# A change to a kernel

A Trainium2 kernel in raw Bass. Each change is traced through the code before it is run; then its result is given, and at the end why.

## The inputs

From the reference program:

~~~python
kernel_name = 'mk_gnn_preln_d2_gnn_r32_39b532'
~~~

The reference program's inputs, by name, type and shape:

~~~text
x: float32 [50000, 256]
src: int32 [25000]
dst: int32 [25000]
edge_attr_10: float32 [25000, 10]
edge_attr_4: float32 [25000, 4]
L0_gnn_w_00_0: float32 [64, 64]
L0_gnn_w_11_0: float32 [64, 64]
L0_gnn_w_01_1: float32 [64, 64]
L0_gnn_w_10_1: float32 [64, 64]
L0_gnn_fc_w1: float32 [10, 64]
L0_gnn_fc_w2: float32 [64, 1]
L1_gnn_W: float32 [8, 256, 32]
L1_gnn_a: float32 [8, 64]
~~~

## The kernel

This version passes the check below. Parts that the changes do not touch are left out, as marked.

~~~python
from contextlib import ExitStack
import numpy as np
import concourse.bass as bass
from concourse import mybir
P = 128
NODES, EDGES, FEAT = 50000, 25000, 256
MUL = 64
HEADS, HID = 8, 32
HIDDEN = 64
TILES = -(-EDGES // P)
EPAD = TILES * P
G = 4
NG = TILES // G
HALF = TILES // 2
GE = G * P
FW = FEAT + HEADS
PAD_NODE = NODES
DUMMY = NODES + 1
DUMMY_TILES = 4 * G
OUT_ROWS = DUMMY + DUMMY_TILES * P
BIG = 1.0e30
EPS = 1e-5
SLOPE = 0.2
LEN_IN = 10
# ... lines 25 to 34 stand in the diff
ALU = mybir.AluOpType
ACT = mybir.ActivationFunctionType
AX_X = mybir.AxisListType.X
F32 = mybir.dt.float32
I32 = mybir.dt.int32
SRC, LAST_ROW, FIRST_ROW, DST, END, START, FROM_PREV, FROM_NEXT = range(8)
def wait_past(eng, sem, value):
    if not isinstance(value, int) or value > 0:
        eng.wait_ge(sem, value)
def wait_apart(eng, ticks, sem, value):
    if not isinstance(value, int) or value > 0:
        eng.wait_ge(sem, value)
        eng.sem_inc(ticks)
def for_groups(eng, depth, body):
    end = (NG - 2) // depth * depth
    for g in range(depth):
        body(g, g, 0)
    with eng.Fori(1, end // depth) as n:
        for slot in range(depth):
            body(n * depth + slot, slot, n)
    for g in range(end, NG):
        body(g, g % depth, g // depth)
def after(slot, n, depth, by=1):
    return (slot + by) % depth, n + (slot + by) // depth
def there(g):
    return not isinstance(g, int) or 0 <= g < NG
def over_heads(ap, g=G):
    return ap.unsqueeze(3).broadcast_to([P, g, HEADS, HID])
def tiles_of(g):
# ... lines 64 to 69 stand in the diff
    PARTS = 4
    PART = EPAD // PARTS
    with ExitStack() as ctx:
        sb = lambda name, shape, dt=F32: ctx.enter_context(nc.sbuf_tensor(f"order_{name}", shape, dt))
        sem = lambda name: ctx.enter_context(nc.semaphore(f"order_{name}"))
        seen = sb("seen", [HALF, 2, 2, P], I32)
        seen_f = sb("seen_f", [HALF, 2, 2, P])
        falls = sb("falls", [HALF, 2 * P])
        fell = sb("fell", [HALF, 1])
        ones = sb("ones", [HALF, 1])
# ... lines 80 to 83 left out
        own_i = sb("own_i", [P, TILES], I32)
        own = sb("own", [P, TILES])
# ... lines 86 to 105 left out
        ctx.enter_context(nc.allow_non_contiguous_dma(reason="single columns of the records, where edges are unsorted"))
        block = ctx.enter_context(nc.Block())
# ... lines 108 to 111 left out
        def _(sp):
            for k in range(2):
                sp.dma_start(seen[:, k], io.dst[k:k + EPAD].rearrange("(h q p) -> q h p", h=2, p=P)).then_inc(seen_in, 16)
            with sp.If(is_unsorted(sp)):
# ... lines 116 to 120 left out
                with sp.Fori(0, TILES) as t:
                    edges = bass.ds(t * P, P)
                    later = bass.ds(t * P + 1, P)
                    sp.dma_start(record[:, 0:1], io.src[edges].unsqueeze(1)).then_inc(record_in, 16)
                    sp.dma_start(record[:, 1:2], io.dst[later].unsqueeze(1)).then_inc(record_in, 16)
# ... lines 126 to 133 left out
                for c in range(LEN_IN):
                    sp.dma_start(io.lens_w[c], whole[:, 6 + c]).then_inc(working, 16)
                for at in (0, EPAD + 1):
                    sp.dma_start(io.dst_w[at:at + 1], io.dst[at:at + 1]).then_inc(working, 16)
                sp.wait_ge(working, 16 * (5 + LEN_IN))
            with sp.Else():
                sp.dma_start(io.src_w, io.src).then_inc(working, 16)
                sp.dma_start(io.dst_w, io.dst).then_inc(working, 16)
                sp.dma_start(io.attr_w, io.attr).then_inc(working, 16)
                sp.dma_start(io.lens_w, io.lens).then_inc(working, 16)
                sp.wait_ge(working, 64)
        @block.gpsimd
        def _(pool):
            pool.memset(ones[:], 1.0).then_inc(lower_made, 1)
            pool.memset(lower[:], 1.0).then_inc(lower_made, 1)
            pool.wait_ge(lower_made, 2)
            pool.affine_select(out=lower[:], in_=lower[:], compare_op=ALU.is_gt, fill=0.0, base=0,
                               pattern=[[-1, P]], channel_multiplier=1).then_inc(lower_made, 1)
            with pool.If(is_unsorted(pool)):
                with pool.Fori(0, TILES) as t:
                    wait_apart(pool, ticks, record_in, t * 64 + 64)
                    wait_apart(pool, ticks, ranked, t + 1)
                    pool.indirect_dma_start(io.table, bass.IndirectOffsetOnAxis(ap=rank[:], axis=0), record[:], None,
                                            bounds_check=EPAD - 1, oob_is_err=True).then_inc(sent, 16)
                pool.wait_ge(sent, 16 * TILES)
                pool.sem_inc(table_full)
            with pool.Else():
                pool.sem_inc(ticks)
        @block.tensor
        def _(pe):
            pe.wait_ge(lower_made, 1)
            pe.wait_ge(checked, 1)
            pe.matmul(io.psum[0:1, 0, 0:1], fell[:], ones[:], start=True, stop=True).then_inc(counted, 1)
        @block.vector
        def _(dve):
# ... lines 169 to 179 left out
            with dve.If(is_unsorted(dve)):
                for c in range(PARTS):
                    dve.wait_ge(part_in, 16 * (c + 1))
                    dve.tensor_scalar(twice[:, c * PART:(c + 1) * PART], part_i[:], 2.0, None, ALU.mult).then_inc(part_used, 1)
                dve.wait_ge(own_in, 16)
                dve.tensor_scalar(own[:], own_i[:], 2.0, None, ALU.mult).then_inc(part_used, 1)
                dve.wait_ge(part_used, PARTS + 1)
                dve.wait_ge(lower_made, 3)
                with dve.Fori(0, TILES) as t:
# ... lines 189 to 194 left out
                    dve.scalar_tensor_tensor(compared[:, 0:P], tile, mine, lower[:], ALU.is_equal, ALU.mult).then_inc(dve_step, 1)
# ... lines 196 to 206 left out
def prepare(nc, io, sh):
    with ExitStack() as ctx:
        sb = lambda name, shape, dt=F32: ctx.enter_context(nc.sbuf_tensor(f"prepare_{name}", shape, dt))
        sem = lambda name: ctx.enter_context(nc.semaphore(f"prepare_{name}"))
        raw_place = sb("raw_place", [HALF, 2, P], I32)
        raw = sb("raw", [HALF, 4, 2, P], I32)
        own = sb("own", [HALF, 2, P])
        prv = sb("prv", [HALF, 2, P])
        nxt = sb("nxt", [HALF, 2, P])
        is_first = sb("is_first", [HALF, 2, P])
        is_last = sb("is_last", [HALF, 2, P])
        first_mask = sb("first_mask", [HALF, 2, P])
        last_mask = sb("last_mask", [HALF, 2, P])
        place = sb("place", [HALF, 2, P])
        dummy_i = sb("dummy_i", [HALF, 2, P], I32)
        dummy = sb("dummy", [HALF, 2, P])
        work = sb("work", [HALF, 2, P])
        ends = sb("ends", [HALF, 2, P])
        starts = sb("starts", [HALF, 2, P])
        cols = sb("cols", [HALF, 8, 2, P])
        one = sb("one", [HALF, 2, 1])
# ... lines 228 to 242 stand in the diff
        masks_made = sem("masks_made")
        cols_made = sem("cols_made")
        cols_turned = sem("cols_turned")
        hidden_in = sem("hidden_in")
        hidden_done = sem("hidden_done")
        factor_in = sem("factor_in")
        factor_used = sem("factor_used")
        block = ctx.enter_context(nc.Block())
        ps = sh.psum
        @block.sync
        def _(sp):
            for k, shift in enumerate((None, 0, 1, 2)):
# ... lines 255 to 295 stand in the diff
        def _(dve):
            steps = [0]
            def chain(ins):
# ... lines 299 to 305 stand in the diff
            dve.wait_ge(edges_in, 80)
            dve.tensor_copy(cols[:, SRC], raw[:, 0]).then_inc(dve_step, 1)
            dve.tensor_copy(prv[:], raw[:, 1]).then_inc(dve_step, 1)
            dve.tensor_copy(own[:], raw[:, 2]).then_inc(dve_step, 1)
            steps[0] += 3
            chain(dve.tensor_copy(nxt[:], raw[:, 3]))
            dve.tensor_tensor(is_first[:], own[:], prv[:], ALU.not_equal).then_inc(dve_step, 1)
            dve.tensor_scalar(cols[:, DST], own[:], float(NODES - 1), None, ALU.min).then_inc(dve_step, 1)
# ... lines 314 to 316 left out
            dve.tensor_scalar(first_mask[:], is_first[:], -BIG, None, ALU.mult).then_inc(masks_made, 1)
            dve.tensor_scalar(last_mask[:], is_last[:], -BIG, None, ALU.mult).then_inc(masks_made, 1)
            chain(dve.tensor_tensor(work[:], own[:], dummy[:], ALU.subtract))
            chain(dve.tensor_tensor(work[:], work[:], is_last[:], ALU.mult))
            chain(dve.tensor_tensor(cols[:, LAST_ROW], work[:], dummy[:], ALU.add))
            chain(dve.tensor_tensor(work[:], own[:], dummy[:], ALU.subtract))
            chain(dve.tensor_tensor(work[:], work[:], is_first[:], ALU.mult))
            chain(dve.tensor_tensor(cols[:, FIRST_ROW], work[:], dummy[:], ALU.add))
            chain(dve.tensor_scalar(work[:], is_last[:], -999.0, 999.0, ALU.mult, ALU.add))
# ... lines 326 to 329 left out
            chain(dve.scalar_tensor_tensor(work[:], place[:], 1.0, is_first[:], ALU.add, ALU.mult))
# ... lines 331 to 334 left out
            chain(dve.tensor_copy(cols[:, END], ends[:]))
            chain(dve.tensor_copy(cols[:, START], starts[:]))
            for col, flag, near, into, at in ((FROM_PREV, is_first, 0, ends, P - 1), (FROM_NEXT, is_last, P - 1, starts, 0)):
                chain(dve.memset(cols[:, col], -1.0))
                chain(dve.tensor_scalar(one[:], flag[:, :, near:near + 1], -1.0, 1.0, ALU.mult, ALU.add))
# ... lines 340 to 346 stand in the diff
            for c in range(2):
                wc = sh.w_c[:, c, 0:FEAT].rearrange("p (h d) -> p h d", h=HEADS)
                for k, out in ((0, sh.w_c[:, c, FEAT:FW]), (1, sh.w_dst[:, c])):
                    chain(dve.tensor_tensor(wprod[:], wc, a_all[:, :, k * HID:(k + 1) * HID], ALU.mult))
                    chain(dve.tensor_reduce(out, wprod[:], AX_X, ALU.add))
            for half in range(4):
                dve.wait_ge(cols_turned, half + 1)
                for k in (2 * half, 2 * half + 1):
                    at = k % 2 * TILES
# ... lines 356 to 367 stand in the diff
                    at = (k % 2 * 2 + h) * HALF
# ... lines 369 to 386 stand in the diff
            for_groups(pe, 4, group)
        @block.scalar
        def _(act):
# ... lines 390 to 396 stand in the diff
    ln.depth = depth
    sb = lambda name, shape, dt=F32: ctx.enter_context(nc.sbuf_tensor(f"{phase}_{name}", shape, dt))
    sem = lambda name: ctx.enter_context(nc.semaphore(f"{phase}_{name}"))
    ln.rows = sb("rows", [P, depth, G, FEAT])
    ln.parts = sb("parts", [P, depth, G, 6])
# ... lines 402 to 420 left out
def gather_rows(pool, ln, table, index_slot, slot, tiles=range(G)):
    for u in tiles:
        pool.indirect_dma_start(ln.rows[:, slot, u], None, table,
                                bass.IndirectOffsetOnAxis(ap=index_slot[:, u:u + 1], axis=0),
                                bounds_check=ln.bound, oob_is_err=False).then_inc(ln.rows_in[slot], 16)
def statistics(dve, ln, j, slot, n, by_act=False):
    dve.wait_ge(ln.rows_in[slot], n * 16 * G + 16 * G)
    for u in range(G):
        last = dve.bn_stats(ln.parts[:, slot, u], ln.rows[:, slot, u])
    last.then_inc(ln.parts_done, 1)
    dve.wait_ge(ln.parts_done, j + 1)
    dve.memset(ln.spare[:], 0.0)
    for u in range(G):
        last = dve.bn_aggr(ln.mean_var[:, slot, u], ln.parts[:, slot, u])
    last.then_inc(ln.mean_done, 1)
# ... lines 436 to 440 left out
def relu(dve, ln, slot):
    for u in range(G):
        last = dve.tensor_scalar(ln.rows[:, slot, u], ln.rows[:, slot, u], ln.mean_var[:, slot, u, 0:1], 0.0,
                                 ALU.subtract, ALU.max)
    last.then_inc(ln.relu_done, 1)
def relu_by_act(act, ln, j, slot):
    act.wait_ge(ln.var_ready, j + 1)
    for u in range(G):
        last = act.activation(ln.rows[:, slot, u], ln.rows[:, slot, u], ACT.Relu, bias=ln.minus_mean[:, slot, u:u + 1])
    last.then_inc(ln.relu_done, 1)
def load_exp_and_ln(nc, act):
    act.add_instruction(mybir.InstLoadActFuncSet(name=nc.get_next_instruction_name(), act_func_set_id=EXP_LN_SET, ins=[], outs=[]))
def guess_inverse_std(act, ln, j, slot):
# ... lines 454 to 458 left out
    act.activation(ln.guess[:, slot], ln.log_var[:], ACT.Exp, scale=-0.5).then_inc(ln.guess_ready, 1)
def inverse_std(dve, ln, j, slot):
    dve.wait_ge(ln.guess_ready, j + 1)
    wait_past(dve, ln.rstd_ready, j)
    dve.scalar_tensor_tensor(ln.factor[:], ln.var_eps[:, slot], -0.5, ln.guess[:, slot], ALU.mult, ALU.mult).then_inc(ln.newton_step, 1)
    dve.wait_ge(ln.newton_step, j * 2 + 1)
    dve.tensor_tensor(ln.factor[:], ln.factor[:], ln.guess[:, slot], ALU.mult).then_inc(ln.newton_step, 1)
    dve.wait_ge(ln.newton_step, j * 2 + 2)
    dve.scalar_tensor_tensor(ln.rstd[:, slot], ln.factor[:], 1.5, ln.guess[:, slot], ALU.add, ALU.mult).then_inc(ln.rstd_ready, 1)
def layer0(nc, io, sh):
    D = 4
    UW = 4 * P
    with ExitStack() as ctx:
        sb = lambda name, shape, dt=F32: ctx.enter_context(nc.sbuf_tensor(f"layer0_{name}", shape, dt))
        sem = lambda name: ctx.enter_context(nc.semaphore(f"layer0_{name}"))
        ln = start_stats(ctx, nc, D, "layer0")
# ... lines 475 to 481 left out
        msg = sb("msg", [P, D, G, FEAT])
# ... lines 483 to 489 left out
        sum_done = sem("sum_done")
        sum_out = sem("sum_out")
        msg_done = sem("msg_done")
        msg_out = sem("msg_out")
        ticks = sem("ticks")
# ... lines 495 to 500 stand in the diff
            out_bound = pool.to_reg(OUT_ROWS - 1)
            def take_sources(g, slot):
                wait_apart(pool, ticks, prod_ready, g - D + 1)
                pool.tensor_copy(src_slot[:, slot], sh.index[SRC][:, tiles_of(g)]).then_inc(src_copied, 1)
                wait_apart(pool, ticks, src_copied, g + 1)
            def take_targets(g, slot, n):
                wait_apart(pool, ticks, scattered[slot], n * 16 * G)
                pool.tensor_copy(dst_slot[:, slot], sh.index[LAST_ROW][:, tiles_of(g)]).then_inc(dst_copied, 1)
                wait_apart(pool, ticks, dst_copied, g + 1)
            def scatter(g, slot, u):
                wait_apart(pool, ticks, msg_out, g * G + u + 1)
                pool.indirect_dma_start(io.nodes, bass.IndirectOffsetOnAxis(ap=dst_slot[:, slot, u:u + 1], axis=0),
# ... lines 513 to 538 stand in the diff
        def _(dve):
            def products(g, slot, q):
                inverse_std(dve, ln, g, slot)
                dve.wait_ge(ln.relu_done, g + 1)
                wait_past(dve, msg_done, (g - 1) * G)
                dve.wait_ge(ln.rstd_ready, g + 1)
                dve.tensor_tensor(scaled[:, q], sh.coef[:, tiles_of(g)],
                                  ln.rstd[:, slot].unsqueeze(2).broadcast_to([P, G, 4]), ALU.mult).then_inc(scaled_done, 1)
                for k, col in enumerate((END, FROM_PREV)):
                    dve.tensor_tensor(sel[:, q, k], sh.iota[:].unsqueeze(1).broadcast_to([P, G, P]),
                                      sh.index[col][:, tiles_of(g)].unsqueeze(2).broadcast_to([P, G, P]), ALU.is_equal)
                dve.wait_ge(scaled_done, g + 1)
                s0 = ln.rows[:, slot, :, 0:MUL]
                s1 = ln.rows[:, slot, :, MUL:FEAT].rearrange("p g (i m) -> p g i m", m=3)
# ... lines 553 to 556 left out
                dve.tensor_tensor(by_part[:], s1, c1.unsqueeze(2).broadcast_to([P, G, MUL, 3]), ALU.mult).then_inc(parts_made, 1)
                dve.tensor_tensor(out[:, :, 0:MUL], s0, c0.broadcast_to([P, G, MUL]), ALU.mult)
                dve.tensor_tensor(mixed[:, :, :, 0], s0.unsqueeze(2).broadcast_to([P, G, 3, MUL]),
                                  c1.unsqueeze(3).broadcast_to([P, G, 3, MUL]), ALU.mult)
                dve.tensor_tensor(mixed[:, :, :, 1], s1.rearrange("p g i m -> p g m i"),
                                  c0.unsqueeze(3).broadcast_to([P, G, 3, MUL]), ALU.mult)
                dve.wait_ge(parts_made, g + 1)
                dve.tensor_reduce(out[:, :, MUL:P], by_part[:], AX_X, ALU.add).then_inc(prod_ready, 1)
            def group(g, slot, n):
                if there(g + 1):
                    statistics(dve, ln, g + 1, *after(slot, n, D))
                    relu(dve, ln, (slot + 1) % D)
                products(g, slot, slot % 2)
# ... lines 570 to 573 left out
        def _(pe):
            def sum_runs(g, q, u):
# ... lines 576 to 579 left out
                for c in range(UW // P):
                    last = pe.matmul(acc[u % 2][:, c * P:(c + 1) * P], prod[:, q, u, c * P:(c + 1) * P],
                                     sel[:, q, 0, u], start=(c == 0), stop=True, skip_group_check=True)
                last.then_inc(sum_done, 1)
# ... lines 584 to 599 left out
            def group(g, slot, n):
                for u in range(G):
                    if u < G - 1:
                        sum_runs(g, slot % 2, u + 1)
                    elif there(g + 1):
                        sum_runs(g + 1, (slot + 1) % 2, 0)
                    messages(g, slot, u)
# ... lines 607 to 609 left out
        def _(act):
            load_exp_and_ln(nc, act)
            def sums_out(g, u):
                k = g * G + u
                act.wait_ge(sum_done, k + 1)
                wait_past(act, msg_done, k - 1)
                act.activation(summed[:, u % 2], acc[u % 2], ACT.Copy).then_inc(sum_out, 1)
            def group(g, slot, n):
                for u in range(G):
                    if u < G - 1:
                        sums_out(g, u + 1)
                    elif there(g + 1):
                        sums_out(g + 1, 0)
                    if u == 0:
                        wait_past(act, scattered[slot], n * 16 * G)
                    act.wait_ge(msg_done, g * G + u + 1)
                    act.activation(msg[:, slot, u], ps[:, 4 + u % 2, 0:FEAT], ACT.Copy).then_inc(msg_out, 1)
                    if u == 2 and there(g + 2):
                        guess_inverse_std(act, ln, g + 2, (slot + 2) % D)
            for g in range(2):
                guess_inverse_std(act, ln, g, g)
            sums_out(0, 0)
            for_groups(act, D, group)
def project(nc, io, sh):
    D = 4
    with ExitStack() as ctx:
        sb = lambda name, shape, dt=F32: ctx.enter_context(nc.sbuf_tensor(f"project_{name}", shape, dt))
        sem = lambda name: ctx.enter_context(nc.semaphore(f"project_{name}"))
# ... lines 638 to 654 left out
        block = ctx.enter_context(nc.Block())
        ps = sh.psum
        @block.sync
        def _(sp):
            def load_mask(g, slot):
                wait_apart(sp, ticks, top_done, g - D + 1)
                sp.dma_start(mask[:, slot], io.first_mask[edges_of(g)].partition_broadcast(HEADS)).then_inc(mask_in[slot], 16)
            def group(g, slot, n):
                if there(g + 2):
                    load_mask(g + 2, (slot + 2) % D)
                wait_apart(sp, ticks, wh_out, (g + 1) * G)
                sp.dma_start(io.wh[edges_of(g)].rearrange("(u p) f -> p u f", p=P), wh[:, slot]).then_inc(wh_stored[slot], 16)
                wait_apart(sp, ticks, top_done, g + 1)
                sp.dma_start(io.top[:, edges_of(g)], top[:, slot]).then_inc(top_stored[slot], 16)
            for g in range(2):
                load_mask(g, g)
            for_groups(sp, D, group)
            for slot in range(D):
                sp.wait_ge(wh_stored[slot], 16 * len(range(slot, NG, D)))
                sp.wait_ge(top_stored[slot], 16 * len(range(slot, NG, D)))
        @block.gpsimd
        def _(pool):
            ln.bound = pool.to_reg(NODES - 1)
            def gather(g, slot):
                wait_apart(pool, ticks, turn_done, (g - D + 1) * G)
                pool.tensor_copy(src_slot[:, slot], sh.index[SRC][:, tiles_of(g)]).then_inc(src_copied, 1)
                wait_apart(pool, ticks, src_copied, g + 1)
                gather_rows(pool, ln, io.nodes, src_slot[:, slot], slot)
            def group(g, slot, n):
                if there(g + 3):
                    gather(g + 3, (slot + 3) % D)
            for g in range(3):
                gather(g, g)
            for_groups(pool, D, group)
        @block.vector
        def _(dve):
            def running_max(g, slot, n):
                dve.wait_ge(score_turned, (g + 1) * G)
                dve.wait_ge(mask_in[slot], n * 16 + 16)
                wait_past(dve, top_stored[slot], n * 16)
                if isinstance(g, int) and g == 0:
                    initial = -BIG
                else:
                    dve.wait_ge(top_done, g)
                    initial = top[:, (slot + D - 1) % D, GE - 1:GE]
                dve.tensor_tensor_scan(top[:, slot], mask[:, slot], ps[0:HEADS, 6 + slot % 2], initial,
                                       ALU.add, ALU.max).then_inc(top_done, 1)
            def group(g, slot, n):
                if there(g + 2):
                    statistics(dve, ln, g + 2, *after(slot, n, D, 2))
                    relu(dve, ln, (slot + 2) % D)
                if there(g + 1):
                    wait_past(dve, wh_out, (g - 2) * G)
                    inverse_std(dve, ln, g + 1, (slot + 1) % D)
                if there(g - 1):
                    running_max(g - 1, *after(slot, n - 1, D, D - 1))
            for g in range(2):
                statistics(dve, ln, g, g, 0)
                relu(dve, ln, g)
            inverse_std(dve, ln, 0, 0)
            for_groups(dve, D, group)
            running_max(NG - 1, (NG - 1) % D, (NG - 1) // D)
        @block.tensor
        def _(pe):
            def turn(g, slot, u):
# ... lines 720 to 722 left out
                for c in range(2):
                    last = pe.transpose(ps[:, u % 2, c * P:(c + 1) * P], ln.rows[:, slot, u, c * P:(c + 1) * P], sh.ident[:])
                last.then_inc(turn_done, 1)
            def product(g, slot, u):
# ... lines 727 to 729 left out
                for c in range(2):
                    last = pe.matmul(ps[:, 2 + u % 2, 0:FW], turned[:, u % 2, c * P:(c + 1) * P], sh.w_c[:, c],
                                     start=(c == 0), stop=(c == 1))
                last.then_inc(wh_done, 1)
            def turn_score(g, slot, u):
# ... lines 735 to 737 left out
                pe.transpose(ps[0:HEADS, 6 + slot % 2, u * P:(u + 1) * P], wh[:, slot, u, FEAT:FW],
                             sh.ident[:]).then_inc(score_turned, 1)
            def group(g, slot, n):
                for u in range(G):
                    if u < G - 1:
                        turn(g, slot, u + 1)
                    elif there(g + 1):
                        turn(g + 1, (slot + 1) % D, 0)
                    product(g, slot, u)
                    if u:
                        turn_score(g, slot, u - 1)
                    elif there(g - 1):
                        turn_score(g - 1, (slot + D - 1) % D, G - 1)
# ... lines 751 to 754 left out
        def _(act):
            load_exp_and_ln(nc, act)
            def rows_out(g, u):
                k = g * G + u
                act.wait_ge(turn_done, k + 1)
                wait_past(act, wh_done, k - 1)
                act.activation(turned[:, u % 2], ps[:, u % 2, 0:2 * P], ACT.Copy).then_inc(turn_out, 1)
            def group(g, slot, n):
                for u in range(G):
                    if u < G - 1:
                        rows_out(g, u + 1)
                    elif there(g + 1):
                        rows_out(g + 1, 0)
                    if u == 0:
                        act.wait_ge(ln.rstd_ready, g + 1)
                        wait_past(act, wh_stored[slot], n * 16)
                        wait_past(act, score_turned, (g - D + 1) * G)
                    act.wait_ge(wh_done, g * G + u + 1)
                    act.activation(wh[:, slot, u], ps[:, 2 + u % 2, 0:FW], ACT.Copy,
                                   scale=ln.rstd[:, slot, u:u + 1]).then_inc(wh_out, 1)
                    if u == 1 and there(g + 2):
                        guess_inverse_std(act, ln, g + 2, (slot + 2) % D)
            for g in range(2):
                guess_inverse_std(act, ln, g, g)
            rows_out(0, 0)
            for_groups(act, D, group)
def layer1(nc, io, sh):
    D = 4
    with ExitStack() as ctx:
        sb = lambda name, shape, dt=F32: ctx.enter_context(nc.sbuf_tensor(f"layer1_{name}", shape, dt))
        sem = lambda name: ctx.enter_context(nc.semaphore(f"layer1_{name}"))
# ... lines 786 to 823 left out
        block = ctx.enter_context(nc.Block())
        ps = sh.psum
# ... lines 826 to 829 left out
        def _(sp):
            def load(j, slot):
                wait_apart(sp, ticks, weighted_ready, j - D + 1)
                edges = edges_of(group_of(j))
                sp.dma_start(mask[:, slot], io.last_mask[edges].partition_broadcast(HEADS)).then_inc(tops_in[slot], 16)
                sp.dma_start(top[:, slot], io.top[:, edges]).then_inc(tops_in[slot], 16)
                sp.dma_start(wh[:, slot], io.wh[edges].rearrange("(u p) f -> p u f", p=P)).then_inc(wh_in[slot], 16)
            def group(j, slot, n):
                if there(j + 3):
                    load(j + 3, (slot + 3) % D)
            for j in range(3):
                load(j, j)
            for_groups(sp, D, group)
        @block.gpsimd
        def _(pool):
            ln.bound = pool.to_reg(NODES - 1)
            out_bound = pool.to_reg(OUT_ROWS - 1)
            def take_targets(j, slot):
                wait_apart(pool, ticks, turn_done, (j - D + 1) * G)
                pool.tensor_copy(dst_slot[:, slot], sh.index[DST][:, tiles_of(group_of(j))]).then_inc(dst_copied, 1)
                wait_apart(pool, ticks, dst_copied, j + 1)
            def take_firsts(j, slot, n):
                wait_apart(pool, ticks, scattered[slot], n * 16 * G)
                pool.tensor_copy(out_slot[:, slot], sh.index[FIRST_ROW][:, tiles_of(group_of(j))]).then_inc(out_copied, 1)
                wait_apart(pool, ticks, out_copied, j + 1)
                wait_apart(pool, ticks, result_ready, j + 1)
            def scatter(slot, u):
                pool.indirect_dma_start(io.nodes, bass.IndirectOffsetOnAxis(ap=out_slot[:, slot, u:u + 1], axis=0),
                                        result[:, slot, u], None, bounds_check=out_bound,
                                        compute_op=ALU.add).then_inc(scattered[slot], 16)
            def group(j, slot, n):
                near, back = (slot + 3) % D, (slot + 1) % D
                behind = there(j - 3)
                if there(j + 3):
                    take_targets(j + 3, near)
                for v in range(G):
                    if there(j + 3):
                        gather_rows(pool, ln, io.nodes, dst_slot[:, near], near, (v,))
                    if behind:
                        if v == 0:
                            take_firsts(j - 3, *after(slot, n - 1, D, 1))
                        scatter(back, G - 1 - v)
# ... lines 872 to 880 left out
            for slot in range(D):
                pool.wait_ge(scattered[slot], 16 * G * len(range(slot, NG, D)))
        @block.vector
        def _(dve):
# ... lines 885 to 895 left out
            def logits(j, slot, n):
# ... lines 897 to 900 left out
                dve.tensor_tensor(dst_score[:], scores[slot % 2][:, :, 0:HEADS],
                                  ln.rstd[:, slot].unsqueeze(2).broadcast_to([P, G, HEADS]), ALU.mult).then_inc(score_step, 1)
# ... lines 903 to 907 left out
                dve.scalar_tensor_tensor(leaky[:], logit[:], SLOPE, logit[:], ALU.mult, ALU.max).then_inc(score_step, 1)
# ... lines 909 to 911 left out
            def selections(j, q):
                wait_apart(dve, ticks, total_done, (j - 1) * G)
                for k, col in enumerate((START, FROM_NEXT)):
                    last = dve.tensor_tensor(sel[:, q, k], sh.iota[:].unsqueeze(1).broadcast_to([P, G, P]),
                                             sh.index[col][:, tiles_of(group_of(j))].unsqueeze(2).broadcast_to([P, G, P]),
                                             ALU.is_equal)
                last.then_inc(sel_ready, 1)
            def weigh(j, slot):
                dve.wait_ge(exp_done, j + 1)
                out = weighted[:, slot % 2]
                dve.tensor_tensor(out[:, :, 0:FEAT].rearrange("p g (h d) -> p g h d", h=HEADS),
                                  wh[:, slot, :, 0:FEAT].rearrange("p g (h d) -> p g h d", h=HEADS),
                                  over_heads(out[:, :, FEAT:FW]), ALU.mult).then_inc(weighted_ready, 1)
            def quotients(j, slot, n):
                dve.wait_ge(total_out, (j + 1) * G)
                dve.tensor_scalar(denom[:], total[:, slot, :, FEAT:FW], 1e-30, None, ALU.max).then_inc(result_step, 1)
# ... lines 928 to 931 left out
                dve.tensor_tensor(result[:, slot].rearrange("p g (h d) -> p g h d", h=HEADS),
                                  total[:, slot, :, 0:FEAT].rearrange("p g (h d) -> p g h d", h=HEADS),
                                  over_heads(inv[:]), ALU.mult).then_inc(result_ready, 1)
            def group(j, slot, n):
                logits(j, slot, n)
                if there(j - 2):
                    quotients(j - 2, *after(slot, n - 1, D, 2))
                selections(j, slot % 2)
                if there(j + 2):
                    prepare_group(j + 2, *after(slot, n, D, 2))
                weigh(j, slot)
# ... lines 943 to 948 left out
        def _(pe):
            def turn(j, slot, v):
# ... lines 951 to 954 left out
                for c in range(2):
                    last = pe.transpose(ps[:, v % 2, c * P:(c + 1) * P], ln.rows[:, slot, u, c * P:(c + 1) * P], sh.ident[:])
                last.then_inc(turn_done, 1)
            def score(j, slot, v):
# ... lines 959 to 966 left out
                pe.transpose(scores[slot % 2][:, u, HEADS:2 * HEADS], run_top[:, slot, u * P:(u + 1) * P],
                             sh.ident[0:HEADS, 0:HEADS]).then_inc(scored, 1)
# ... lines 969 to 976 left out
            def add_next(j, slot, v):
# ... lines 978 to 984 left out
                pe.matmul(ps[:, 4 + v % 2, 0:FW], sel[:, slot % 2, 1, u], before, start=False, stop=True).then_inc(total_done, 1)
# ... lines 986 to 997 left out
            def group(j, slot, n):
                step(j, slot, there(j - 1), there(j + 1))
            step(-1, D - 1, False, True)
            for_groups(pe, D, group)
            step(NG, NG % D, True, False)
        @block.scalar
        def _(act):
            load_exp_and_ln(nc, act)
            def rows_out(j, v):
# ... lines 1007 to 1009 left out
                act.activation(turned[:, v % 2], ps[:, v % 2, 0:2 * P], ACT.Copy).then_inc(turn_out, 1)
            def sums_out(j, slot, v):
# ... lines 1012 to 1014 left out
                act.activation(total[:, slot, G - 1 - v], ps[:, 4 + v % 2, 0:FW], ACT.Copy).then_inc(total_out, 1)
            def exponentials(j, q):
                act.wait_ge(below_ready, j + 1)
                wait_past(act, total_done, (j - 1) * G)
                act.activation(weighted[:, q, :, FEAT:FW], below[:, q], ACT.Exp).then_inc(exp_done, 1)
            def step(j, slot, sums, turns):
                if turns:
                    rows_out(j + 1, 0)
                for v in range(G):
                    if turns and v < G - 1:
                        rows_out(j + 1, v + 1)
                    if sums:
                        sums_out(j - 1, (slot + D - 1) % D, v)
                    if v == 1 and there(j):
# ... lines 1029 to 1035 stand in the diff
            for j in range(2):
                relu_by_act(act, ln, j, j)
                guess_inverse_std(act, ln, j, j)
            step(-1, D - 1, False, True)
            for_groups(act, D, group)
            step(NG, NG % D, True, False)
INPUTS = (("x", (NODES, FEAT), F32), ("src", (EPAD,), I32), ("dst", (EPAD + 2,), I32), ("spare_rows", (HALF, 2, P), I32),
          ("attr", (P, TILES, 4), F32),
          ("lens", (LEN_IN, EPAD), F32), ("attr_rows", (EPAD, 4), F32), ("lens_rows", (EPAD, LEN_IN), F32), ("w_a", (P, MUL), F32), ("w_b", (P, MUL), F32),
          ("fc_w1", (LEN_IN, HIDDEN), F32), ("fc_w2", (HIDDEN, 1), F32), ("w_c", (FEAT, FEAT), F32),
          ("a", (HEADS, 2 * HID), F32))
def build(nc):
    io, sh = Shared(), Shared()
    (io.x, io.src, io.dst, io.spare_rows, io.attr, io.lens, io.attr_rows, io.lens_rows, io.w_a, io.w_b, io.fc_w1,
     io.fc_w2, io.w_c, io.a) = [nc.dram_tensor(name, shape, dt, kind="ExternalInput").ap() for name, shape, dt in INPUTS]
    io.nodes = nc.dram_tensor("nodes", (OUT_ROWS, FEAT), F32, kind="ExternalOutput").ap()
    io.table = nc.dram_tensor("edge_table", (EPAD, RECORD), I32, kind="Internal").ap()
    io.src_w = nc.dram_tensor("src_work", (EPAD,), I32, kind="Internal").ap()
    io.dst_w = nc.dram_tensor("dst_work", (EPAD + 2,), I32, kind="Internal").ap()
    io.attr_w = nc.dram_tensor("attr_work", (P, TILES, 4), F32, kind="Internal").ap()
    io.lens_w = nc.dram_tensor("lens_work", (LEN_IN, EPAD), F32, kind="Internal").ap()
    io.first_mask = nc.dram_tensor("first_mask_rows", (EPAD,), F32, kind="Internal").ap()
    io.last_mask = nc.dram_tensor("last_mask_rows", (EPAD,), F32, kind="Internal").ap()
    io.wh = nc.dram_tensor("wh_rows", (EPAD, FW), F32, kind="Internal").ap()
    io.top = nc.dram_tensor("top_rows", (HEADS, EPAD), F32, kind="Internal").ap()
    with ExitStack() as ctx:
# ... lines 1062 to 1067 stand in the diff
        sh.index = [sb(f"index{k}", [P, TILES], I32 if k < END else F32) for k in range(8)]
        sh.coef = sb("coef", [P, TILES, 4])
        sh.w_a = sb("w_a_sb", [P, MUL])
        sh.w_b = sb("w_b_sb", [P, MUL])
        sh.w_c = sb("w_c_sb", [P, 2, FW])
        sh.w_dst = sb("w_dst_sb", [P, 2, HEADS])
# ... lines 1074 to 1077 left out
def layout(x, src, dst, edge_attr_10, edge_attr_4, L0_gnn_w_00_0, L0_gnn_w_11_0, L0_gnn_w_01_1, L0_gnn_w_10_1,
           L0_gnn_fc_w1, L0_gnn_fc_w2, L1_gnn_W, L1_gnn_a):
    pad = EPAD - EDGES
    attr_rows = np.concatenate([edge_attr_4, np.zeros((pad, 4), edge_attr_4.dtype)])
    lens_rows = np.concatenate([edge_attr_10, np.zeros((pad, LEN_IN), edge_attr_10.dtype)])
    return {
        "x": x,
        "src": np.concatenate([src, np.zeros(pad, src.dtype)]),
        "dst": np.concatenate([np.full(1, -1, dst.dtype), dst, np.full(pad, PAD_NODE, dst.dtype),
                               np.full(1, PAD_NODE + 1, dst.dtype)]),
        "spare_rows": (DUMMY + np.arange(EPAD, dtype=dst.dtype) % (DUMMY_TILES * P)).reshape(2, HALF, P).transpose(1, 0, 2),
        "attr": attr_rows.reshape(TILES, P, 4).transpose(1, 0, 2),
        "attr_rows": attr_rows,
        "lens": lens_rows.T,
# ... lines 1092 to 1094 left out
        "fc_w1": L0_gnn_fc_w1,
        "fc_w2": L0_gnn_fc_w2,
# ... lines 1097 to 1107 left out
~~~

## The check

Each version is built for the chip and then run in the instruction-level simulator with its race detector on. The run must end, and the outputs must be finite and agree with the reference within bounds. A version can fail by a data race, a semaphore race, a deadlock, NaN or inf, wrong values, a read of memory that it has not written, or a refusal by the build. The simulator fills memory that was never written with NaN and refuses most reads of bytes that still belong to an earlier tile.

## Change 1, to the kernel above

~~~diff
--- before.py
+++ after.py
@@ -25,10 +25,16 @@
 EXP_LN_SET = 6
 STEPS = 8
 RECORD = 2 + 4 + LEN_IN
+RT = HALF // NG
 COPY_ROWS = 1024
-COPY_LAST = NODES - (NG - 1) * COPY_ROWS
+COPIES = -(-NODES // COPY_ROWS)
+COPY_LAST = NODES - (COPIES - 1) * COPY_ROWS
 COPY_RUN = 16
-assert TILES % G == 0 and TILES % 2 == 0 and COPY_LAST % COPY_RUN == 0 and 0 < COPY_LAST <= COPY_ROWS
+COPY_SLOTS = 4
+COPY_ROUNDS = (COPIES - 1) // COPY_SLOTS
+EARLY_ROUNDS = 6
+assert TILES % G == 0 and HALF % NG == 0 and COPY_LAST % COPY_RUN == 0 and 0 < COPY_LAST <= COPY_ROWS
+assert COPY_ROUNDS * COPY_SLOTS == COPIES - 1
 W_SCALE = float(1.0 / np.sqrt(2.0 * MUL) * 1.679177 / np.sqrt(64.0) / np.sqrt(16.0))
 W_SCALE_11 = float(W_SCALE / np.sqrt(3.0))
 RADIAL_SCALE = float(1.0 / np.sqrt(10.0))
@@ -64,6 +70,20 @@
     return bass.ds(g * G, G)
 def edges_of(g):
     return bass.ds(g * GE, GE)
+def copy_nodes(sp, io, sh, first, end):
+    def copy(k, slot, count=COPY_ROWS):
+        rows = bass.ds(k * COPY_ROWS, count)
+        sp.dma_start(io.nodes[rows].rearrange("(a b) c -> a (b c)", b=COPY_RUN),
+                     io.x[rows].rearrange("(a b) c -> a (b c)", b=COPY_RUN)).then_inc(sh.copied[slot], 16)
+    if first == 0:
+        for slot in range(COPY_SLOTS):
+            copy(slot, slot)
+    with sp.Fori(max(first, 1), end) as n:
+        for slot in range(COPY_SLOTS):
+            wait_apart(sp, sh.copy_ticks, sh.copied[slot], n * 16)
+            copy(n * COPY_SLOTS + slot, slot)
+    if end == COPY_ROUNDS:
+        copy(COPIES - 1, 0, COPY_LAST)
 class Shared:
     pass
 def order_edges(nc, io):
@@ -228,15 +248,15 @@
         a_all = sb("a_all", [P, HEADS, 2 * HID])
         wprod = sb("wprod", [P, HEADS, HID])
         attr = sb("attr", [P, TILES, 4])
-        fc1 = sb("fc1", [LEN_IN, HIDDEN])
-        fc2 = sb("fc2", [HIDDEN, 1])
-        lens = sb("lens", [LEN_IN, 4, GE])
-        hidden = sb("hidden", [HIDDEN, 2, GE])
+        fc1 = sb("fc1", [2 * LEN_IN, 2 * HIDDEN])
+        fc2 = sb("fc2", [2 * HIDDEN, 2])
+        lens = sb("lens", [2 * LEN_IN, HALF * P])
+        hidden = sb("hidden", [2 * HIDDEN, 2, RT * P])
         zeros = sb("zeros", [P, FEAT])
         edges_in = sem("edges_in")
         weights_in = sem("weights_in")
-        lens_in = [sem(f"lens_in{s}") for s in range(4)]
-        copied = sem("copied")
+        lens_in = sem("lens_in")
+        spare_rows_out = sem("spare_rows_out")
         masks_out = sem("masks_out")
         made = sem("made")
         dve_step = sem("dve_step")
@@ -255,41 +275,35 @@
                 flat = io.src_w if shift is None else io.dst_w[shift:shift + EPAD]
                 sp.dma_start(raw[:, k], flat.rearrange("(h q p) -> q h p", h=2, p=P)).then_inc(edges_in, 16)
             sp.dma_start(dummy_i[:], io.spare_rows).then_inc(edges_in, 16)
-            sp.dma_start(fc1[:], io.fc_w1).then_inc(weights_in, 16)
-            sp.dma_start(fc2[:], io.fc_w2).then_inc(weights_in, 16)
+            for h in range(2):
+                sp.dma_start(lens[h * LEN_IN:(h + 1) * LEN_IN], io.lens_w[:, h * HALF * P:(h + 1) * HALF * P]).then_inc(lens_in, 16)
+            sp.wait_ge(made, 6)
+            for h in range(2):
+                sp.dma_start(fc1[h * LEN_IN:(h + 1) * LEN_IN, h * HIDDEN:(h + 1) * HIDDEN], io.fc_w1).then_inc(weights_in, 16)
+                sp.dma_start(fc2[h * HIDDEN:(h + 1) * HIDDEN, h:h + 1], io.fc_w2).then_inc(weights_in, 16)
             sp.dma_start(sh.w_a[:], io.w_a).then_inc(weights_in, 16)
             sp.dma_start(sh.w_b[:], io.w_b).then_inc(weights_in, 16)
             sp.dma_start(sh.w_c[:, :, 0:FEAT], io.w_c.rearrange("(c p) n -> p c n", p=P)).then_inc(weights_in, 16)
             sp.dma_start(a_all[:], io.a.partition_broadcast(P)).then_inc(weights_in, 16)
             sp.dma_start(attr[:], io.attr_w).then_inc(weights_in, 16)
-            def load(g, slot):
-                wait_past(sp, hidden_in, g - 3)
-                sp.dma_start(lens[:, slot], io.lens_w[:, edges_of(g)]).then_inc(lens_in[slot], 16)
-            def group(g, slot, n):
-                if there(g + 3):
-                    load(g + 3, (slot + 3) % 4)
-                rows = bass.ds(g * COPY_ROWS, COPY_LAST if isinstance(g, int) and g == NG - 1 else COPY_ROWS)
-                sp.dma_start(io.nodes[rows].rearrange("(a b) c -> a (b c)", b=COPY_RUN),
-                             io.x[rows].rearrange("(a b) c -> a (b c)", b=COPY_RUN)).then_inc(copied, 16)
-            for g in range(3):
-                load(g, g)
-            for_groups(sp, 4, group)
+            sp.dma_start(io.nodes[PAD_NODE:DUMMY], zeros[0:1]).then_inc(spare_rows_out, 16)
+            sp.dma_start(io.nodes[DUMMY:OUT_ROWS].rearrange("(a p) c -> p a c", p=P),
+                         zeros[:].unsqueeze(1).broadcast_to([P, DUMMY_TILES, FEAT])).then_inc(spare_rows_out, 16)
+            copy_nodes(sp, io, sh, 0, EARLY_ROUNDS)
             sp.wait_ge(masks_made, 2)
             sp.dma_start(io.first_mask.rearrange("(h q p) -> q h p", h=2, p=P), first_mask[:]).then_inc(masks_out, 16)
             sp.dma_start(io.last_mask.rearrange("(h q p) -> q h p", h=2, p=P), last_mask[:]).then_inc(masks_out, 16)
-            sp.wait_ge(made, 3)
-            sp.dma_start(io.nodes[PAD_NODE:DUMMY], zeros[0:1]).then_inc(copied, 16)
-            sp.dma_start(io.nodes[DUMMY:OUT_ROWS].rearrange("(a p) c -> p a c", p=P),
-                         zeros[:].unsqueeze(1).broadcast_to([P, DUMMY_TILES, FEAT])).then_inc(copied, 16)
-            sp.wait_ge(copied, 16 * (NG + 2))
+            sp.wait_ge(spare_rows_out, 32)
             sp.wait_ge(masks_out, 32)
         @block.gpsimd
         def _(pool):
             pool.iota(sh.iota_i[:], [[1, P]], base=0, channel_multiplier=0).then_inc(made, 1)
             pool.iota(raw_place[:], [[0, 2], [1, P]], base=0, channel_multiplier=0).then_inc(made, 1)
+            pool.memset(sh.ident[:], 0.0).then_inc(made, 1)
             pool.memset(zeros[:], 0.0).then_inc(made, 1)
-            pool.memset(sh.ident[:], 0.0).then_inc(made, 1)
-            pool.wait_ge(made, 4)
+            pool.memset(fc1[:], 0.0).then_inc(made, 1)
+            pool.memset(fc2[:], 0.0).then_inc(made, 1)
+            pool.wait_ge(made, 6)
             pool.affine_select(out=sh.ident[:], in_=sh.ident[:], compare_op=ALU.not_equal, fill=1.0, base=0,
                                pattern=[[-1, P]], channel_multiplier=1).then_inc(made, 1)
         @block.vector
@@ -299,7 +313,7 @@
                 steps[0] += 1
                 ins.then_inc(dve_step, 1)
                 dve.wait_ge(dve_step, steps[0])
-            dve.wait_ge(made, 4)
+            dve.wait_ge(made, 2)
             dve.tensor_copy(sh.iota[:], sh.iota_i[:]).then_inc(dve_step, 1)
             dve.tensor_copy(place[:], raw_place[:]).then_inc(dve_step, 1)
             steps[0] += 2
@@ -340,7 +354,7 @@
                 chain(dve.scalar_tensor_tensor(one[:], into[:, :, near:near + 1], 1.0, one[:], ALU.add, ALU.mult))
                 chain(dve.tensor_scalar(cols[:, col, :, at:at + 1], one[:], -1.0, None, ALU.add))
             dve.tensor_copy(one[:], one[:]).then_inc(cols_made, 1)
-            dve.wait_ge(weights_in, 112)
+            dve.wait_ge(weights_in, 144)
             chain(dve.tensor_scalar(sh.w_a[0:MUL], sh.w_a[0:MUL], W_SCALE, None, ALU.mult))
             chain(dve.tensor_scalar(sh.w_a[MUL:P], sh.w_a[MUL:P], W_SCALE_11, None, ALU.mult))
             chain(dve.tensor_scalar(sh.w_b[:], sh.w_b[:], W_SCALE, None, ALU.mult))
@@ -356,12 +370,15 @@
                     dve.tensor_copy(sh.index[k][:], ps[:, half, at:at + TILES])
             def group(g, slot, n):
                 dve.wait_ge(factor_in, g + 1)
-                dve.tensor_tensor(sh.coef[:, tiles_of(g), :], attr[:, tiles_of(g), :],
-                                  ps[:, 6 + slot % 2, 0:G].unsqueeze(2).broadcast_to([P, G, 4]), ALU.mult).then_inc(factor_used, 1)
+                tiles = bass.ds(g * RT, RT)
+                halves = lambda ap: ap.rearrange("p (h t) c -> p h t c", h=2)[:, :, tiles]
+                factors = ps[:, 6 + slot % 2, 0:2 * RT].rearrange("p (t h) -> p h t", h=2)
+                dve.tensor_tensor(halves(sh.coef[:]), halves(attr[:]),
+                                  factors.unsqueeze(3).broadcast_to([P, 2, RT, 4]), ALU.mult).then_inc(factor_used, 1)
             for_groups(dve, 4, group)
         @block.tensor
         def _(pe):
-            pe.wait_ge(made, 5)
+            pe.wait_ge(made, 7)
             pe.wait_ge(cols_made, 1)
             for k in range(8):
                 for h in range(2):
@@ -369,18 +386,19 @@
                     last = pe.transpose(ps[:, k // 2, at:at + HALF], cols[:, k, h], sh.ident[0:HALF, 0:HALF])
                 if k % 2:
                     last.then_inc(cols_turned, 1)
-            pe.wait_ge(weights_in, 112)
+            pe.wait_ge(weights_in, 144)
+            pe.wait_ge(lens_in, 32)
             def hid(g, slot, n):
-                pe.wait_ge(lens_in[slot], n * 16 + 16)
                 wait_past(pe, hidden_done, g - 1)
-                pe.matmul(ps[0:HIDDEN, 4 + slot % 2, :], fc1[:], lens[:, slot], start=True, stop=True).then_inc(hidden_in, 1)
+                pe.matmul(ps[:, 4 + slot % 2, 0:RT * P], fc1[:], lens[:, bass.ds(g * RT * P, RT * P)],
+                          start=True, stop=True).then_inc(hidden_in, 1)
             def group(g, slot, n):
                 if there(g + 1):
                     hid(g + 1, *after(slot, n, 4))
                 pe.wait_ge(hidden_done, g + 1)
                 wait_past(pe, factor_used, g - 1)
-                for u in range(G):
-                    last = pe.matmul(ps[:, 6 + slot % 2, u:u + 1], hidden[:, slot % 2, u * P:(u + 1) * P], fc2[:],
+                for t in range(RT):
+                    last = pe.matmul(ps[:, 6 + slot % 2, 2 * t:2 * t + 2], hidden[:, slot % 2, t * P:(t + 1) * P], fc2[:],
                                      start=True, stop=True)
                 last.then_inc(factor_in, 1)
             hid(0, 0, 0)
@@ -390,7 +408,7 @@
             def group(g, slot, n):
                 act.wait_ge(hidden_in, g + 1)
                 wait_past(act, factor_in, g - 1)
-                act.activation(hidden[:, slot % 2], ps[0:HIDDEN, 4 + slot % 2, :], ACT.Silu, scale=RADIAL_SCALE).then_inc(hidden_done, 1)
+                act.activation(hidden[:, slot % 2], ps[:, 4 + slot % 2, 0:RT * P], ACT.Silu, scale=RADIAL_SCALE).then_inc(hidden_done, 1)
             for_groups(act, 4, group)
 def start_stats(ctx, nc, depth, phase):
     ln = Shared()
@@ -495,6 +513,9 @@
         block = ctx.enter_context(nc.Block())
         ps = sh.psum
         acc = [ps[:, q] for q in range(2)]
+        @block.sync
+        def _(sp):
+            copy_nodes(sp, io, sh, EARLY_ROUNDS, COPY_ROUNDS)
         @block.gpsimd
         def _(pool):
             ln.bound = pool.to_reg(NODES - 1)
@@ -513,26 +534,29 @@
                                         msg[:, slot, u], None, bounds_check=out_bound,
                                         compute_op=ALU.add).then_inc(scattered[slot], 16)
             def group(g, slot, n):
-                near = (slot + 3) % D
-                behind = there(g - 1)
+                near, back = (slot + 3) % D, (slot + 1) % D
+                behind = there(g - 3)
+                if isinstance(g, int) and g == 3:
+                    for s, copied in enumerate(sh.copied):
+                        pool.wait_ge(copied, 16 * len(range(s, COPIES, COPY_SLOTS)))
                 if there(g + 3):
                     take_sources(g + 3, near)
                 if behind:
-                    take_targets(g - 1, *after(slot, n - 1, D, 3))
+                    take_targets(g - 3, *after(slot, n - 1, D, 1))
                 for u in range(G):
                     if there(g + 3):
                         gather_rows(pool, ln, io.x, src_slot[:, near], near, (u,))
                     if behind:
-                        scatter(g - 1, near, u)
+                        scatter(g - 3, back, u)
             pool.memset(msg[:, D - 1, G - 1], 0.0).then_inc(zeroed, 1)
             for g in range(3):
                 take_sources(g, g)
                 gather_rows(pool, ln, io.x, src_slot[:, g], g)
             for_groups(pool, D, group)
-            last = NG - 1
-            take_targets(last, last % D, last // D)
-            for u in range(G):
-                scatter(last, last % D, u)
+            for g in (NG - 3, NG - 2, NG - 1):
+                take_targets(g, g % D, g // D)
+                for u in range(G):
+                    scatter(g, g % D, u)
             for slot in range(D):
                 pool.wait_ge(scattered[slot], 16 * G * len(range(slot, NG, D)))
         @block.vector
@@ -1029,7 +1053,6 @@
                         exponentials(j, slot % 2)
                     if v == 2 and there(j) and there(j + 2):
                         relu_by_act(act, ln, j + 2, (slot + 2) % D)
-                    if v == 3 and there(j) and there(j + 2):
                         guess_inverse_std(act, ln, j + 2, (slot + 2) % D)
             def group(j, slot, n):
                 step(j, slot, there(j - 1), there(j + 1))
@@ -1062,6 +1085,8 @@
         sb = lambda name, shape, dt=F32: ctx.enter_context(nc.sbuf_tensor(name, shape, dt))
         sh.psum = io.psum = ctx.enter_context(nc.psum_tensor("psum", [P, 8, 512], F32))
         order_edges(nc, io)
+        sh.copied = [ctx.enter_context(nc.semaphore(f"nodes_copied{s}")) for s in range(COPY_SLOTS)]
+        sh.copy_ticks = ctx.enter_context(nc.semaphore("copy_ticks"))
         sh.iota_i = sb("iota_i", [P, P], I32)
         sh.iota = sb("iota", [P, P])
         sh.ident = sb("ident", [P, P])
~~~

### Trace

1. Hunks in order.
- Constants: RT, COPIES, COPY_LAST, COPY_SLOTS, COPY_ROUNDS, EARLY_ROUNDS and two asserts.
- `copy_nodes`: DRAM copies x to nodes on SP, using `sh.copied[slot]` and `sh.copy_ticks`.
- `prepare` tensors: fc1 [20,128], fc2 [128,2], lens [20,12544], hidden [128,2,256]; new `lens_in` and `spare_rows_out`.
- `prepare` SP and Pool: loads, zero rows, `made` counts, and copies no longer all waited for in this block.
- `prepare` DVE, PE, ACT: two halves at once, in banks 4 to 7; `weights_in` 144.
- `layer0`: a sync block with the late copies; Pool scatters g-3 instead of g-1.
- `layer1` ACT: the guess moves from v == 3 to v == 2.
- `build`: five semaphores.

2. Constants. TILES = 196, EPAD = 25088, NG = 49, HALF = 98, so RT = 2 and 98 % 49 = 0. COPIES = 49 and COPY_LAST = 50000 - 49152 = 848 = 53 * 16. COPY_ROUNDS = 12 and 12 * 4 = 48. Both asserts hold.

3. Copy loops. `copy_nodes(..., 0, 6)` issues k = 0..3, then n = 1..5 issues k = 4..23. Layer0 runs n = 6..11 for k = 24..47, then k = 48 on slot 0. At n = 6 the wait is 96, and six copies have gone out on that slot (rounds 0..5), so it needs all of them. At n = 11 the wait is 176, with eleven issued. No slot has two copies in flight at such a wait. The last copy is issued without a wait while k = 44 may still fly on slot 0. The only later wait on that semaphore is Pool's, for `16 * len(range(0, 49, 4))` = 208 = 13 * 16, the full total; the others get 192. The skill's warning about two DMAs sharing a semaphore concerns partial counts, so it does not bite. Rows end at 50000, so row PAD_NODE is untouched.

4. Do copies crossing the block edge hurt? They go DRAM to DRAM, so no released SBUF is involved. `sh.copied` is created in `build` before `prepare` and lives on. Readers of x only share reads. The first other accessor of the node rows is the layer0 scatter. Zero rows are waited for with `spare_rows_out` 32, from two DMAs.

5. Is every copy finished before the first scatter? `for_groups` calls groups 0..3 with Python ints. `there(g - 3)` is false for 0..2. At g = 3 the four waits stand before `take_targets(0, ...)` and `scatter(0, 0, u)`. All scatters follow on the Pool queue. SP depends on nothing of Pool's in this block, so those waits end.

6. Scatter indices. At g = 3: `after(3, -1, 4, 1)` = (0, 0), back = 0. At g = 4: `after(0, 0, 4, 1)` = (1, 0), back = 1, group 1. At g = 44 (slot 0, n 11): (1, 10), group 41 = 4*10+1. At g = 48, group 45 is sent, and the tail sends 46, 47, 48 with slots 2, 3, 0. `dst_copied` counts 1, 2, ... in the same order. Each group is scattered once, so the final waits match.

7. Does the longer lag deadlock? ACT writing msg of group g waits for scatter g-4, which Pool issues in group g-1. There Pool waits for `prod_ready` g-1, that is products of g-2. Products(g-2) wait for `msg_done` (g-3)*4, messages through g-4, which need no msg of group g. Rows for g+2 are gathered in the same Pool group g-1, whose scatters need only `msg_out` of g-4. ACT's guess of g+2, at u == 2, needs those rows, and nothing behind it is awaited by them. For g = 4 ACT needs scatter 0 from Pool group 3: `prod_ready` 3, products(2), `msg_done` 4, all reachable since groups 0..3 do not wait on scatters. No cycle.

8. Do scatters collide on dummy rows? These rows repeat every 16 tiles, four groups. `take_targets` waits `scattered[slot]` for n*64, so group g starts after g-4 landed. Both msg and dst_slot have four slots, and ACT's wait on `scattered[slot]` protects msg.

9. `made`. Increments: iota, iota, ident, zeros, fc1, fc2 = 6, then affine_select = 7. DVE waits 2 and reads only `iota_i` and `raw_place`, the first two. Can a later Pool instruction count early? The GPSIMD queue is strict FIFO, and an instruction completes when all eight cores have; each core works in order, so the first two are covered. SP waits 6 before writing fc1, fc2 or reading zeros. PE waits 7 for ident.

10. Weights. fc1 twice, fc2 twice, w_a, w_b, w_c, a_all, attr: nine DMAs, 144. `lens_in` is 2 * 16 = 32. Both are waited for in full. `lens` blocks are [10, 12544] rows of 50176 bytes; halves cover columns 0..12543 and 12544..25087. The off-diagonal zeros of fc1 and fc2 are written by the memsets, and the DMA blocks are ordered after them by `made` 6. Does the column load `fc2[..., h:h + 1]` need the non-contiguous permission? Its last dimension has one element and the source is (64, 1); whether the builder objects to a tile column is not shown, and the `order_edges` permission has ended. This stays a small unknown, no finding.

11. Radial products. `hid`: stationary [20,128], moving [20,256] at offset g*256; at g = 48 it ends at 12544, exactly the width. The output is 256 fp32 in bank 4 or 5, within a bank. Reuse: `hidden_done` g-1 means ACT read group g-2. ACT rewrites `hidden[:, slot % 2]` after `factor_in` g-1. The factor matmuls write columns 0:2 and 2:4 of bank 6 or 7 after `factor_used` g-1. Each is start=True; clearing bits leaves the first pair's data, and nothing accumulates. PE and DVE meet different banks.

12. Layout. Column 2t+h holds tile g*2+t of half h, since rows 64h..64h+63 of hidden meet only fc2 column h. DVE reads "p (t h) -> p h t" and writes tile h*98 + g*2 + t of coef with the same attr tile. At g = 48 this is tiles 96, 97, 194, 195. Shapes are [P,2,2,4], three free dimensions, as the step-0 broadcast needs; one input is PSUM and one SBUF, which is legal.

13. Space. lens grows by 41984 bytes a partition and hidden shrinks by 2048. The visible prepare tensors total about 87 KB with shared ones near 14 KB, far below the roughly 208 KiB usable.

14. Mask stores now come behind the early copies. `masks_made` does not depend on them, and SP has already issued every load DVE and PE want. No cycle.

15. Layer1 guess. `relu_by_act(j + 2)` just before waits `var_ready` j+3, so the variance is ready. The inner waits of the guess are left out. The step skipped over, `sums_out(j - 1, ..., 3)`, feeds only totals; DVE's `quotients(j - 2)` needs `total_out` (j-1)*G, earlier sums. The printed code gives no cycle or early overwrite.

16. Weighing. No fault follows from the printed lines. The riskiest new access is the scatter-add onto nodes while copies from another block may fly; the four full-count `sh.copied` waits at g == 3 close it. Residual doubt lies in the fc2 column DMA and unseen lines. The forecast is a pass.

Verdict before the run: it passes the check (chance of passing: 84 in 100).

### Result

The version passed the check.

## Why change 1 passed

A near version failed with a semaphore race:

~~~text
SemaphoreRace: SP (I-309) waits for semaphore $115 nodes_copied >= 16, which can be met by SP (I-296) (incremented it to 16) and also by SP (I-298) (incremented it to 48): on hardware the wait may pass after either.
~~~

From that version to this one (the hunks that bear on the fault; 2 others are left out):

~~~diff
--- before.py
+++ after.py
@@ -31,7 +31,9 @@
 COPY_LAST = NODES - (COPIES - 1) * COPY_ROWS
 COPY_RUN = 16
-COPY_AHEAD = 3
-EARLY_COPIES = 24
+COPY_SLOTS = 4
+COPY_ROUNDS = (COPIES - 1) // COPY_SLOTS
+EARLY_ROUNDS = 6
 assert TILES % G == 0 and HALF % NG == 0 and COPY_LAST % COPY_RUN == 0 and 0 < COPY_LAST <= COPY_ROWS
+assert COPY_ROUNDS * COPY_SLOTS == COPIES - 1
 W_SCALE = float(1.0 / np.sqrt(2.0 * MUL) * 1.679177 / np.sqrt(64.0) / np.sqrt(16.0))
 W_SCALE_11 = float(W_SCALE / np.sqrt(3.0))
@@ -70,15 +72,17 @@
     return bass.ds(g * GE, GE)
 def copy_nodes(sp, io, sh, first, end):
-    def copy(k, count):
+    def copy(k, slot, count=COPY_ROWS):
         rows = bass.ds(k * COPY_ROWS, count)
         sp.dma_start(io.nodes[rows].rearrange("(a b) c -> a (b c)", b=COPY_RUN),
-                     io.x[rows].rearrange("(a b) c -> a (b c)", b=COPY_RUN)).then_inc(sh.copied, 16)
-    for k in range(first, first + COPY_AHEAD):
-        copy(k, COPY_ROWS)
-    with sp.Fori(first + COPY_AHEAD, min(end, COPIES - 1)) as k:
-        wait_apart(sp, sh.copy_ticks, sh.copied, (k - COPY_AHEAD + 1) * 16)
-        copy(k, COPY_ROWS)
-    if end == COPIES:
-        copy(COPIES - 1, COPY_LAST)
+                     io.x[rows].rearrange("(a b) c -> a (b c)", b=COPY_RUN)).then_inc(sh.copied[slot], 16)
+    if first == 0:
+        for slot in range(COPY_SLOTS):
+            copy(slot, slot)
+    with sp.Fori(max(first, 1), end) as n:
+        for slot in range(COPY_SLOTS):
+            wait_apart(sp, sh.copy_ticks, sh.copied[slot], n * 16)
+            copy(n * COPY_SLOTS + slot, slot)
+    if end == COPY_ROUNDS:
+        copy(COPIES - 1, 0, COPY_LAST)
 class Shared:
     pass
@@ -534,5 +538,6 @@
                 behind = there(g - 3)
                 if isinstance(g, int) and g == 3:
-                    pool.wait_ge(sh.copied, 16 * COPIES)
+                    for s, copied in enumerate(sh.copied):
+                        pool.wait_ge(copied, 16 * len(range(s, COPIES, COPY_SLOTS)))
                 if there(g + 3):
                     take_sources(g + 3, near)
@@ -1081,5 +1086,5 @@
         sh.psum = io.psum = ctx.enter_context(nc.psum_tensor("psum", [P, 8, 512], F32))
         order_edges(nc, io)
-        sh.copied = ctx.enter_context(nc.semaphore("nodes_copied"))
+        sh.copied = [ctx.enter_context(nc.semaphore(f"nodes_copied{s}")) for s in range(COPY_SLOTS)]
         sh.copy_ticks = ctx.enter_context(nc.semaphore("copy_ticks"))
         sh.iota_i = sb("iota_i", [P, P], I32)
~~~

The riskiest part is pacing the DRAM copies: SP keeps several in flight, and their completions are not FIFO. In the near version three copies went out first, all incrementing the single `sh.copied`. The first loop wait, `(k - COPY_AHEAD + 1) * 16` at k = 3, was for 16. The message says that SP I-309's wait for 16 can be met by I-296 or by I-298, which brought the count to 48. These are likely the first and third copies.

The rule comes from the message, and the Trainium skill's DMA page agrees: DMAs in flight that share a semaphore can fill a count between them, so it wants one semaphore per slot.

Here `.then_inc(sh.copied[slot], 16)` gives each of four slots its own semaphore. `wait_apart(sp, sh.copy_ticks, sh.copied[slot], n * 16)` waits for all n copies issued on that slot: 96 at n = 6, 176 at n = 11. Copy 48 follows copy 44 on slot 0 unwaited, but the only later wait is Pool's full total, 208, with 192 on the other slots.

Those four waits at `g == 3` precede the first `scatter`, so no scatter-add meets an unfinished copy of `io.nodes`. In the near version the early wait only paced copies, and Pool waited for `16 * COPIES`. By the printed code the ambiguity would not change data on a chip; not run.

The trace in hindsight. The forecast was right. Step 3 decided it by checking that each slot's wait equals everything issued on that slot (96 and 176) and that the finals are 208 and 192; step 5 added that those totals precede the first scatter. The result settles step 10's doubt about the `fc2[..., h:h + 1]` load: the build accepted it. Step 15 rested partly on the left-out lines of `guess_inverse_std`, and step 16 kept doubt for unseen lines; the simulator pass covers both for the check only.

To carry over. When DMA copies are paced with several in flight, check that each intermediate wait counts every increment issued so far on its semaphore, except those ordered after the increments it counts, or give each slot its own; with two copies in flight on one semaphore and not ordered with each other, a wait that counts one must count both.
